# A change to a kernel

A Trainium2 kernel in raw Bass. Each change is traced through the code before it is run; then its result is given, and at the end why.

## The inputs

From the reference program:

~~~python
kernel_name = 'mk_adj_resnorm_d2_adj_r2_a6f018'
~~~

The reference program's inputs, by name, type and shape:

~~~text
x: float32 [16, 512, 128]
adj: float32 [512, 512]
L0_gnn_alpha_train: float32 [512]
L0_gnn_w: float32 [128, 128]
L0_gnn_d: float32 [128]
L0_gnn_fc_in_w: float32 [128, 128]
L0_gnn_fc_in_b: float32 [128]
L1_gnn_W1: float32 [256, 128]
L1_gnn_b1: float32 [256]
L1_gnn_g1: float32 [256]
L1_gnn_be1: float32 [256]
L1_gnn_W2: float32 [128, 256]
L1_gnn_b2: float32 [128]
L1_gnn_g2: float32 [128]
L1_gnn_be2: float32 [128]
~~~

## The kernel

This version passes the check below. Parts that the changes do not touch are left out, as marked.

~~~python
from contextlib import ExitStack
from math import comb
import concourse.bass as bass
from concourse import mybir
F32 = mybir.dt.float32
F16 = mybir.dt.float16
BF16 = mybir.dt.bfloat16
ALU = mybir.AluOpType
ACT = mybir.ActivationFunctionType
AX_X = mybir.AxisListType.X
EULER_STEPS = 8
DT = 1.0 / EULER_STEPS
EPS = 1e-5
X_SCALE = 2.0 ** 6
L_SCALE = 2.0 ** 10
C_SCALE = 2.0 ** 8
W_SCALE = 2.0 ** 8
G_SCALE = 2.0 ** 4
def resnorm_kernel(nc, x, adj, alpha, w, d, fc_w, fc_b, W1, b1, g1, be1, W2, b2, g2, be2, out):
    B, N, D = x.shape
    H = W1.shape[0]
    P = 128
    T = N // P
    HT = H // P
    GB = 4
    G = B // GB
    K3 = 3
    COEFS = EULER_STEPS + 1
    CW = D + 1
    NB = 8
    assert D == P and GB * P == N == 512 and K3 * K3 == COEFS and T == 4
    PLAN = ([("rows1", 7), ("m1_0", 1), ("wt", 0)] + [(f"m1_{t}", 1 + t) for t in range(1, T)] + [("r", 7), ("pow0", 2), ("pow1", 3)]
            + list(zip([f"m2_{t}" for t in range(T)], (0, 5, 6, 1)))
            + [("pow2", 4), ("rows2", 7), ("y1_0", 2), ("y1_1", 3), ("f0", 0), ("f1", 5), ("f2", 6),
# ... lines 35 to 41 stand in the diff
    Y_PLAN = [("p1a", 2), ("p4a", 0), ("p1b", 5), ("p4b", 7), ("p2a", 4), ("p2b", 3), ("p6a", 1), ("p7a", 6),
              ("p5a", 2), ("p6b", 5), ("p7b", 4), ("p3a", 3), ("p5b", 1), ("p3b", 6)]
    Y_READS = [("c11a", 2), ("c11b", 2), ("u2a", 1), ("u3a", 1), ("c21a", 1), ("c22a", 1), ("u2b", 1), ("u3b", 1),
               ("c21b", 1), ("c12a", 1), ("c22b", 1), ("c12b", 1)]
    Y_SPLIT = ["c11a", "c11b", "c21a", "c22a", "c21b", "c12a", "c22b", "c12b"]
    Y_LOW = {name: n + 1 - len(Y_SPLIT) for n, name in enumerate(Y_SPLIT)}
    BLOCKS = {"11": (0, 0), "12": (0, 1), "21": (1, 0), "22": (1, 1)}
    S2_ORDER = ("11", "12", "22", "21")
    S_BANK = {"c": {"11": 2, "12": 3, "22": 1, "21": 6}, "d": {"21": 0, "12": 2, "11": 5, "22": 3}}
    P_PLAN = {"c": [("p1c", 0), ("p2c", 2), ("p6c", 5), ("p7c", 4), ("p4c", 6), ("p5c", 7), ("p3c", 3)],
              "d": [("p1d", 4), ("p2d", 5), ("p6d", 6), ("p7d", 7), ("p4d", 0), ("p5d", 1), ("p3d", 2)]}
    G_PLAN = (Y_PLAN + list(zip([f"s2_{q}" for q in S2_ORDER], (0, 5, 4, 7))) + [("ec", 1)] + P_PLAN["c"]
              + P_PLAN["d"] + [("ed", 3)] + [(f"agg{b}", 4 + b) for b in range(GB)]
              + [(f"z{n}", n) for n in range(GB * HT)])
    G_READS = (Y_READS + [(f"s2_{q}", 1) for q in S2_ORDER]
# ... lines 57 to 59 left out
    G_BANK = dict(G_PLAN)
    G_NTH = {name: n + 1 for n, (name, _) in enumerate(G_PLAN)}
    G_READ = {name: sum(k for _, k in G_READS[:n + 1]) for n, (name, _) in enumerate(G_READS)}
    PER = len(G_PLAN)
    HALF = NB // 2
    V_S = len(Y_PLAN)
    SETUP = len(PLAN) - V_S
# ... lines 67 to 70 left out
    T_SCALE = 4.0
    CONSTS = 6
    STRIP = 32
    STACK = K3 * STRIP
# ... lines 75 to 81 left out
    Z_SCALE = W_SCALE * X_SCALE
    ctx = ExitStack()
    with ctx:
        def sb(name, shape, dt=F32):
            return ctx.enter_context(nc.sbuf_tensor(name, shape, dt))
        def sem(name):
            return ctx.enter_context(nc.semaphore(name))
        banks = ctx.enter_context(nc.psum_tensor("banks", [P, NB, 512], F32))
        def room(name, cols=512):
            return banks[:, BANK[name], 0:cols]
# ... lines 92 to 94 left out
        m_pow = sb("m_pow", [P, 3, 2, T, N], F16)
# ... lines 96 to 99 left out
        bias_step = sb("bias_step", [P, 2, 2, D])
        s2_x1 = sb("s2_x1", [P, 2, 2, GB, 2, D], F16)
        coef = sb("coef", [P, K3, 2, K3 * D], F16)
        bias = sb("bias", [P, K3, T, D])
        w1t = sb("w1t", [P, 2, H], F16)
        w2t = sb("w2t", [P, HT, D])
        ident = sb("ident", [P, P])
        ident16 = sb("ident16", [P, P], F16)
        ones = sb("ones", [P, P])
        sums16 = sb("sums16", [P, T, K3, STRIP], F16)
        scaled_ident = sb("scaled_ident", [P, P], F16)
        scaled_ones = sb("scaled_ones", [P, P], F16)
        pick = sb("pick", [P, 2, 2], F16)
        half = sb("half", [P, 2 * T])
        scratch = sb("scratch", [P, 16])
# ... lines 115 to 119 left out
        shift = sb("shift", [P, T, 2 * T])
# ... lines 121 to 123 left out
        bn_const = sb("bn_const", [P, 2, 3, HT])
        bnw = sb("bnw", [P, 6, HT])
        bn_in = sb("bn_in", [P, 3, HT])
        bn_in2 = sb("bn_in2", [P, 3])
# ... lines 128 to 142 left out
        def setup_view(cols):
            return place_view(next(n for n in range(3) if used[n] + cols <= QUARTER), cols)
# ... lines 145 to 147 left out
        l_split = quarter(1, 1).bitcast(F16).rearrange("p (h t m) -> p h t m", h=2, t=T)
        at_sb = quarter(0, 2).rearrange("p (t m) -> p t m", t=T)
# ... lines 150 to 152 left out
        m_win = [quarter(h, 3).bitcast(F16).rearrange("p (i h t m) -> p i h t m", i=4, h=2, t=2) for h in (1, 0)]
        l3_sum = quarter(0, 1).rearrange("p (t m) -> p t m", t=T)
# ... lines 155 to 161 stand in the diff
        wd_t = setup_view(D)
        w1_sb = setup_view(HT * D).rearrange("p (h d) -> p h d", h=HT)
        w2_sb = setup_view(H)
        dinv_row = setup_view(N)
        g_rows = setup_view(K3 * D // 2).bitcast(F16)
        u_rows = setup_view(N // 2).bitcast(F16)
        bias_cols = setup_view(K3 * STACK).rearrange("p (k r c) -> p k r c", k=K3, r=K3)
# ... lines 169 to 181 left out
        l3_win = x1_flat[:, 0].rearrange("p (i h k m) -> p i h k m", i=4, h=2, k=2)
        b_win = x1_flat[:, 1].rearrange("p (i h b t d) -> p i h b t d", i=4, h=2, b=2, t=2)
        b_win_flat = x1_flat[:, 1].rearrange("p (i h c) -> p i h c", i=4, h=2)
# ... lines 185 to 191 left out
        h_block = {q: s01[:, 0, n] for n, q in enumerate(BLOCKS)}
        t_block = {q: s01[:, 1, n] for n, q in enumerate(BLOCKS)}
        def split_block(q, h):
            i, j = BLOCKS[q]
            return s2_flat.rearrange("p (h i j c) -> p h i j c", h=2, i=2, j=2)[:, h, i, j]
# ... lines 197 to 199 left out
            return rows.unsqueeze(1).broadcast_to((P, 2, 2 * D))
        def bias_block(i, k):
# ... lines 202 to 209 stand in the diff
            k, j = {1: (0, 0), 3: (0, 1), 2: (1, 1), 4: (1, 0)}[i]
            return m_sum[p][:, 2 * k:2 * k + 2, j * (N // 2):(j + 1) * (N // 2)]
        X_SUMS = ((1, x_block(1, 1)), (3, x_block(1, 0)), (2, x_block(0, 0)), (4, x_block(0, 1)))
        X_PLACE = dict(X_SUMS)
        X_NTH = {i: n + 1 for n, (i, _) in enumerate(X_SUMS)}
# ... lines 215 to 229 left out
        x_loaded = sem("x_loaded")
# ... lines 231 to 233 left out
        bank_read = sem("bank_read")
# ... lines 235 to 248 left out
        ahat_f32 = sem("ahat_f32")
# ... lines 250 to 265 left out
        l3_whole = sem("l3_whole")
        l3_summed = sem("l3_summed")
        l3_hi = sem("l3_hi")
        l3_lo = sem("l3_lo")
# ... lines 270 to 275 stand in the diff
        u4_summed = sem("u4_summed")
        ln_stats = sem("ln_stats")
# ... lines 278 to 312 left out
        def _(sp):
# ... lines 314 to 322 left out
            for v in (fc_b, b1, g1, be1, b2, g2, be2):
                n = v.shape[0] // P
                sp.dma_start(rows2[at:at + n, :], v.rearrange("(r p) -> r p", p=P)).then_inc(rows_loaded, 16)
                at += n
            def transpose_x():
                sp.dma_start(x_feats.rearrange("p h t b n -> p (h t b) n"),
                             x_nodes[:, :, :, :, :].rearrange("p h t b d -> p (h t b d)"),
                             transpose=True).then_inc(x_transposed, 16)
            def save_x1(g):
                sp.wait_ge(x1_lo, g * T + T)
                sp.dma_start(x1_kept[g], s2_flat).then_inc(x1_saved, 16)
            sp.wait_ge(x_lo, 1)
# ... lines 335 to 340 stand in the diff
                save_x1(g - 1)
                transpose_x()
            save_x1(G - 1)
            sp.wait_ge(x1_saved, 16 * G)
            for g in range(G):
                sp.dma_start(x1_flat[:, g], x1_kept[g]).then_inc(x1_loaded, 16)
            for pair in range(PAIRS - 1):
                sp.wait_ge(fin_act, pair + 1)
                g, t = divmod(pair * 2, T)
                for j in range(2):
                    sp.dma_start(out_tiled[g, t + j], y_fin[:, pair % PLACES, j]).then_inc(stored[pair % PLACES], 16)
            sp.wait_ge(fin_act, PAIRS)
            sp.dma_start(out_tiled[G - 1, T - 2], y_fin[:, PLACES - 1, 0]).then_inc(last_stored, 16)
# ... lines 354 to 358 left out
        LN_ORDER = ("11", "21", "12", "22")
        L3_ORDER = (2, 3, 4, 1)
# ... lines 361 to 383 left out
        def _(pool):
# ... lines 385 to 393 left out
            def block_sums(p):
                b11, b12, b21, b22 = (m_block(p, i) for i in (1, 3, 4, 2))
# ... lines 396 to 416 left out
            def x1_low(n, q, nth):
                pool.wait_ge(x1_hi, nth + 1)
                pool.tensor_tensor(split_block(q, 1), h_block[q], split_block(q, 0),
                                   ALU.subtract).then_inc(x1_lo, 1)
            pool.wait_ge(act_read, act_nth["m2_whole_3"])
            block_sums(1)
            for i in range(1, 5):
# ... lines 424 to 456 stand in the diff
                pool.tensor_tensor(a22, a21, a22, ALU.add).then_inc(x_summed, 1)
                pool.wait_ge(x_summed, g * 4 - 3)
                pool.tensor_tensor(a21, a11, a21, ALU.subtract).then_inc(x_summed, 1)
                pool.wait_ge(x_summed, g * 4 - 2)
                pool.tensor_tensor(a11, a22, a11, ALU.subtract).then_inc(x_summed, 1)
                pool.wait_ge(x_summed, g * 4 - 1)
                pool.tensor_tensor(a12, a12, a11, ALU.subtract).then_inc(x_summed, 1)
            def y_low(name, g):
                pool.wait_ge(act_read, g * ACT_PER + (ACT_SETUP + act_nth_v[name]))
                pool.tensor_tensor(y_block(name, 1), halves(y_sum[name]), y_block(name, 0),
                                   ALU.subtract).then_inc(y_lo, 1)
            def group(g, first):
# ... lines 469 to 481 stand in the diff
                        x1_low(n - 1, LN_ORDER[n - 1], g * T + n - 1)
                x1_low(T - 1, LN_ORDER[T - 1], g * T + T - 1)
# ... lines 484 to 503 left out
        row_sum, col_sum, degree, dinv, diag_sum = (small[:, n, :] for n in (4, 7, 5, 6, 1))
# ... lines 505 to 510 left out
        def _(act):
# ... lines 512 to 518 left out
            def x_high():
                for ts in X_HALVES:
                    act.activation(x_nodes[:, 0, ts], x_raw[:, ts], ACT.Copy, scale=X_SCALE).then_inc(x_hi, 1)
# ... lines 522 to 555 left out
            for i in range(K3):
                take(f"c{i}", coef[:, i, 0, :], C_SCALE, K3 * D)
            act.wait_ge(matmuls_done, U["u"] + 1)
            act.activation(u_rows[0:STACK, :], room("u")[0:STACK, :], ACT.Identity, scale=1.0 / L_SCALE,
                           bias=first_row[0:STACK, :]).then_inc(act_read, 1)
            act.wait_ge(matmuls_done, U["g"] + 1)
            act.activation(g_rows[0:STACK, :], room("g", K3 * D)[0:STACK, :], ACT.Copy,
                           scale=X_SCALE).then_inc(act_read, 1)
# ... lines 564 to 569 stand in the diff
                    act.wait_ge(matmuls_done, u0 + G_NTH[v])
                    act.activation(dst, banks[:, G_BANK[v], :], ACT.Copy, scale=scale).then_inc(act_read, 1)
                def x_win_high(n):
                    i = X_ORDER[n]
                    act.wait_ge(x_summed, g * 4 + (X_NTH[i] - 4))
                    act.activation(x_win[:, 0, i - 1], X_PLACE[i], ACT.Copy, scale=X_SCALE).then_inc(x_win_hi, 1)
                def p1_out(y):
                    act.wait_ge(matmuls_done, u0 + G_NTH["p1" + y])
                    act.activation(y_p1[y], banks[:, G_BANK["p1" + y], :], ACT.Copy,
                                   scale=1.0 / L_SCALE).then_inc(act_read, 1)
                def y_high(name):
                    act.wait_ge(bank_read, u0 + G_READ[name])
                    act.activation(y_block(name, 0), halves(y_sum[name]), ACT.Copy).then_inc(act_read, 1)
# ... lines 583 to 589 left out
                    for name in Y_SPLIT:
                        y_high(name)
# ... lines 592 to 615 stand in the diff
                        row = h_block[q][:, r * D:(r + 1) * D]
                        ins = act.activation(row, row, ACT.Identity, scale=rstd[:, n, r:r + 1],
                                             bias=shift[:, n, r:r + 1])
# ... lines 619 to 628 stand in the diff
                        z = f"z{b * HT + h}"
                        act.wait_ge(bank_read if last else matmuls_done, u0 + (G_READ if last else G_NTH)[z])
                        act.activation(z_all[:, h, bass.ds(g * (GB * N) + b * N, N)], banks[:, G_BANK[z], :],
                                       ACT.Copy).then_inc(act_read, 1)
# ... lines 633 to 685 left out
        def _(dve):
            steps = [0]
            def step(ins):
                steps[0] += 1
                ins.then_inc(dve_step, 1)
                dve.wait_ge(dve_step, steps[0])
# ... lines 692 to 736 left out
            def degrees():
# ... lines 738 to 746 left out
                dve.tensor_tensor(degree, degree, diag_sum, ALU.subtract).then_inc(deg_ready, 1)
                for r in range(K3):
                    last = dve.tensor_scalar(sums16[:, :, r, 4], l_sum, 1.0 / L_SCALE, None, ALU.mult)
                step(last)
                for r in range(K3):
                    last = dve.scalar_tensor_tensor(sums16[:, :, r, 5], l_sum, 1.0 / L_SCALE, sums16[:, :, r, 4],
                                                    ALU.mult, ALU.subtract)
                last.then_inc(l_sums_ready, 1)
# ... lines 755 to 761 stand in the diff
                    last = dve.tensor_tensor(block_t, block_t, ident[:], ALU.add)
                step(last)
            def x_low(g):
                for n, ts in enumerate(X_HALVES):
                    dve.wait_ge(x_hi, g * 2 + (n + 1))
                    last = dve.scalar_tensor_tensor(x_nodes[:, 1, ts].rearrange("p t b d -> p (t b d)"),
                                                    x_raw[:, ts].rearrange("p t b d -> p (t b d)"), X_SCALE,
                                                    x_nodes[:, 0, ts].rearrange("p t b d -> p (t b d)"),
                                                    ALU.mult, ALU.subtract)
                last.then_inc(x_lo, 1)
# ... lines 772 to 833 left out
            for name, rows, strip, scale, cols in (("u", u_rows, 2, 1.0 / L_SCALE, N), ("g", g_rows, 1, X_SCALE, K3 * D)):
                part = slice(strip * STRIP, (strip + 1) * STRIP)
                dve.wait_ge(act_read, act_nth[name])
                dve.scalar_tensor_tensor(rows[part, :], room(name, cols)[part, :], scale, rows[part, :], ALU.mult,
                                         ALU.subtract).then_inc(bank_read, 1)
            dinv_blocks()
            for t in range(T):
                power(t, 2)
                dve.wait_ge(m_win_hi, 4 + t + 1)
# ... lines 843 to 861 stand in the diff
                for h, part in enumerate(parts):
                    last = dve.bn_aggr(bnmv[:, h, :], part[:, 0:EARLY].rearrange("p b s -> p (b s)"))
                step(last)
                dve.memset(place[..., 3:4], float(EARLY * N))
                dve.tensor_copy(place[..., 4:5], bnmv[:, 0:k, 0:1])
                step(dve.tensor_scalar(place[..., 5:6], bnmv[:, 0:k, 1:2], float(EARLY * N), None, ALU.mult))
            def aggregate(n, part):
                return dve.bn_aggr(bnmv[:, n, :], part.rearrange("p b s -> p (b s)")[:, EARLY * 6 - 3:B * 6])
            def group(g, first, last):
                u0 = g * PER + SETUP
                a0 = g * ACT_PER + ACT_SETUP
                if last:
                    dve.wait_ge(bank_read, u0)
# ... lines 875 to 918 left out
                    c12(1, "b")
                def add_bias(dst, product, i, k, scale):
# ... lines 921 to 934 stand in the diff
                def read(name):
                    dve.wait_ge(bank_read, u0 + G_READ[name])
                def first_sums(blocks, y, k, scale):
                    add_bias(blocks["12"], "p1" + y, 0, k, scale).then_inc(bank_read, 1)
                    read("p1" + y)
                    add_product(blocks["11"], "p2" + y, blocks["12"], scale).then_inc(bank_read, 1)
                def u2_sum(blocks, y, scale):
                    add_product(blocks["12"], "p6" + y, blocks["12"], scale).then_inc(bank_read, 1)
                def u3_sum(blocks, y, k, scale):
                    read("u2" + y)
                    dve.tensor_tensor(tile_rows(blocks["22"]), tile_rows(blocks["12"]),
                                      both_batches(bias_step[:, k].rearrange("p t d -> p (t d)")),
                                      ALU.add).then_inc(u2_stepped, 1)
                    dve.wait_ge(u2_stepped, g * 2 + (2 - k))
                    add_product(blocks["22"], "p7" + y, blocks["22"], scale).then_inc(bank_read, 1)
                def c21_sum(blocks, y, scale):
                    read("u3" + y)
                    add_product(blocks["21"], "p4" + y, blocks["22"], scale).then_inc(bank_read, 1)
                def u4_sum(blocks, y, scale):
                    add_product(blocks["12"], "p5" + y, blocks["12"], scale).then_inc(u4_summed, 1)
# ... lines 955 to 957 left out
                def layernorm(n, q, ready):
# ... lines 959 to 967 left out
                    dve.wait_ge(ln_mv, g * T + (n + 1))
                    dve.tensor_scalar(neg_mean[:, n, 0:GB], mv[:, n, 0:GB, 0], -1.0, None, ALU.mult)
# ... lines 970 to 1004 stand in the diff
                u2_sum(h_block, "d", scale)
                u3_sum(h_block, "d", 0, scale)
                c21_sum(h_block, "d", scale)
                layernorm(1, "21", "c21d")
                u4_sum(h_block, "d", scale)
                add_product(h_block["22"], "p5d", h_block["22"], scale).then_inc(bank_read, 1)
                c12_sum(h_block, "d", 0, scale)
                layernorm(2, "12", "c12d")
# ... lines 1013 to 1021 stand in the diff
                        z = f"z{b * HT + h}"
                        if last:
                            dve.wait_ge(matmuls_done, u0 + G_NTH[z])
# ... lines 1025 to 1118 left out
        def _(pe):
# ... lines 1120 to 1201 left out
            for n in range(K3):
                free(f"f{n}")
                for k in range(K3 * n + 1, min(K3 * n + K3, EULER_STEPS) + 1):
                    at = (k - 1) % K3 * CW
                    mm = pe.matmul(room(f"f{n}")[:, at:at + CW], r_pow[:, (k - 1) * D:k * D], coef_t[:, COEFS - 1, :],
# ... lines 1207 to 1210 left out
            for m in range(T):
                free(f"at_{m}")
                for t in range(T):
                    mm = pe.transpose(room(f"at_{m}")[:, t * P:(t + 1) * P], adj_sb[:, t, m * P:(m + 1) * P], ident[:])
# ... lines 1215 to 1219 left out
            for h in range(HT):
                mm = pe.transpose(room("w12")[:, (HT + h) * D:(HT + h + 1) * D], w2_sb[:, h * P:(h + 1) * P], ident[:])
# ... lines 1222 to 1225 left out
            for i in range(K3):
                free(f"c{i}")
                for k in range(K3):
                    mm = pe.transpose(room(f"c{i}")[:, k * D:(k + 1) * D], coef_t[:, 3 * k + i, 0:D], ident[:])
# ... lines 1230 to 1232 left out
            for k in range(T):
                for h in range(2):
                    mm = pe.matmul(room("u")[0:STACK, :], sums16[:, k].rearrange("p r c -> p (r c)"), m_pow[:, 0, h, k, :],
                                   start=(k == 0 and h == 0), stop=(k == T - 1 and h == 1))
            mm.then_inc(matmuls_done, 1)
            free("g")
            for k in range(K3):
                mm = pe.matmul(room("g")[0:STACK, k * D:(k + 1) * D], bias_cols[:, k].rearrange("p r c -> p (r c)"),
                               ident[:], start=True, stop=True)
            mm.then_inc(matmuls_done, 1)
            for m in range(T):
                free(f"m3_{m}")
                for k in range(T):
                    mm = power(f"m3_{m}", m, k, 2)
# ... lines 1247 to 1254 stand in the diff
                free(f"bias_{t}")
                pe.matmul(room(f"bias_{t}", K3 * D), u_rows[0:STACK, t * P:(t + 1) * P], g_rows[0:STACK, :],
                          start=True, stop=True).then_inc(matmuls_done, 1)
            def group(g, first):
                u0 = g * PER + SETUP
                def block_product(name, sta, mov):
                    dst = banks[:, G_BANK[name], :]
                    for b in range(2):
                        for k in range(2):
                            mm = product(dst[:, b * (N // 2):(b + 1) * (N // 2)], parts(lambda h: sta(h, k, b)),
                                         parts(lambda h: mov(h, k)), b == 0 and k == 0, b == 1 and k == 1)
                    mm.then_inc(matmuls_done, 1)
# ... lines 1267 to 1310 left out
                def s_block(q, k, b, alone):
                    i, j = BLOCKS[q]
                    for c, t in ((0, 0), (0, 1), (1, 0), (1, 1)):
                        at, n = 2 * c + t, 2 * i + t
                        for m in range(K3):
                            mm = product(banks[:, b, at * D:(at + 1) * D],
# ... lines 1317 to 1319 left out
                                         alone and at == 3 and m == K3 - 1)
                    return mm
                def free_bank(b):
                    if first:
                        pe.wait_ge(bank_read, LAST_IN[b] + 1)
# ... lines 1325 to 1330 stand in the diff
                        pe.wait_ge(bank_read, U["y2_3"] + 1)
                    else:
                        pe.wait_ge(y_lo, g * len(Y_SPLIT) + Y_LOW["c" + q[::-1] + "b"])
                    s_block(q, 2, G_BANK["s2_" + q], True).then_inc(matmuls_done, 1)
                if not first:
                    pe.wait_ge(y_lo, g * len(Y_SPLIT) + Y_LOW["c12b"])
                for q in ("11", "12", "22", "21"):
                    free_bank(S_BANK["c"][q])
                    mm = s_block(q, 1, S_BANK["c"][q], q == "22")
                    if q == "22":
                        mm.then_inc(matmuls_done, 1)
                def l3_product(name, alone, sta, mov):
                    dst = banks[:, G_BANK[name], :].rearrange("p (b t d) -> p b t d", b=2, t=2)
                    for t in range(2):
                        for k in range(2):
                            mm = product(dst[:, :, t, :], parts(lambda h: sta(h, k, t)),
                                         parts(lambda h: mov(h, k)), alone and t == 0 and k == 0, t == 1 and k == 1)
                    mm.then_inc(matmuls_done, 1)
                def l3_of(i, j):
                    return lambda h, k, t: m_pow[:, 2, h, 2 * j + k, (2 * i + t) * P:(2 * i + t + 1) * P]
                def l3_sum_of(n):
                    return lambda h, k, t: l3_win[:, n - 1, h, k, t * P:(t + 1) * P]
                def b_of(i, j):
                    return lambda h, k: s2_x1[:, h, i, 2 * j:2 * j + 2, k, :]
                def b_sum_of(n):
                    return lambda h, k: b_win[:, n - 1, h, :, k, :]
# ... lines 1357 to 1375 stand in the diff
                    s_block(q, 0, S_BANK["d"][q], False)
                pe.wait_ge(b_lo, g * 6 + 4)
                after(H_FREED[G_BANK["p1d"]])
                l3_product("p1d", True, l3_of(0, 0), b_of(0, 0))
# ... lines 1380 to 1392 stand in the diff
                after(H_FREED[G_BANK["ed"]])
                s_block("22", 0, G_BANK["ed"], True).then_inc(matmuls_done, 1)
                pe.wait_ge(ahat_lo, T)
                for j in range(2):
                    bs = (2 * j, 2 * j + 1)
                    for i in range(2):
                        nth = g * T + (LN_ORDER.index(f"{i + 1}{j + 1}") + 1)
                        pe.wait_ge(x1_hi, nth)
# ... lines 1401 to 1408 left out
                        for b in bs:
                            for k in (2 * i, 2 * i + 1):
                                mm = pe.matmul(banks[:, G_BANK[f"agg{b}"], :], s2_x1[:, 1, i, b, k % 2, :], ahat[:, 0, k, :],
# ... lines 1412 to 1431 left out
            for n in range(B):
# ... lines 1433 to 1435 left out
                for h in range(HT):
# ... lines 1437 to 1440 left out
                    mm = pe.matmul(banks[:, (HALF + n) % NB, :], w2t[:, h, :],
# ... lines 1442 to 1448 left out
            def add_out(n, b, terms):
                c, at = n // T * 2 + b // 2, b % 2 * N + n % T * P
                for h, k in terms:
                    mm = pe.matmul(out_place(n, b), o_split[:, c, h, at:at + P], gain_diag[:, k, :], start=False,
# ... lines 1453 to 1529 left out
~~~

## The check

Each version is built for the chip and then run in the instruction-level simulator with its race detector on. The run must end, and the outputs must be finite and agree with the reference within bounds. A version can fail by a data race, a semaphore race, a deadlock, NaN or inf, wrong values, a read of memory that it has not written, or a refusal by the build. The simulator fills memory that was never written with NaN and refuses most reads of bytes that still belong to an earlier tile.

## Change 1, to the kernel above

~~~diff
--- before.py
+++ after.py
@@ -35,7 +35,7 @@
                ("y1_2", 1), ("y1_3", 7), ("at_0", 4), ("at_1", 2), ("at_2", 3), ("at_3", 0), ("w12", 5),
                ("y2_0", 6), ("y2_1", 1), ("y2_2", 7), ("y2_3", 4), ("c0", 2), ("c1", 3), ("c2", 0), ("u", 1), ("g", 2),
                ("m3_0", 0), ("m3_1", 2), ("m3_2", 5), ("m3_3", 4), ("dinv", 6)]
-            + list(zip([f"bias_{t}" for t in range(T)], (7, 3, 1, 6))))
+            + list(zip([f"bias_{t}" for t in range(T)], (7, 3, 1, 5))))
     U = {name: n for n, (name, _) in enumerate(PLAN)}
     BANK = dict(PLAN)
     FORMER = {name: max([m for m in range(n) if PLAN[m][1] == b], default=None) for n, (name, b) in enumerate(PLAN)}
@@ -155,7 +155,7 @@
         coef_t = setup_view(COEFS * CW).rearrange("p (j c) -> p j c", j=COEFS)
         forced = setup_view(EULER_STEPS * CW).rearrange("p (j c) -> p j c", j=EULER_STEPS)
         r_pow = early_view(EULER_STEPS * D)
-        dinv_diag = setup_view(T * P).rearrange("p (t m) -> p t m", t=T)
+        dinv_diag = setup_view(T * P).bitcast(F16).rearrange("p (h t m) -> p h t m", h=2, t=T)
         adj_diag = setup_view(T * P).rearrange("p (t m) -> p t m", t=T)
         w_sb = setup_view(D)
         w_t = setup_view(D)
@@ -202,8 +202,10 @@
             return both_batches(bias[:, k, 2 * i:2 * i + 2, :].rearrange("p t d -> p (t d)"))
         def l3_block(i, j):
             return l3_sum[:, 2 * j:2 * j + 2, i * (N // 2):(i + 1) * (N // 2)]
-        L3_PLACE = {1: l3_block(1, 1), 3: l3_block(1, 0), 2: l3_block(0, 0), 4: l3_block(0, 1)}
-        B_SUMS = ((1, "11"), (3, "12"), (2, "22"), (4, "21"))
+        L3_PLACE = {3: l3_block(0, 0), 1: l3_block(1, 0), 2: l3_block(1, 1), 4: l3_block(0, 1)}
+        B_SUMS = ((2, "22"), (3, "12"), (4, "21"), (1, "11"))
+        B_PLACE = dict(B_SUMS)
+        B_SPLIT = ("11", "21", "22")
         def x_block(i, j):
             return x_raw[:, 2 * j:2 * j + 2, 2 * i:2 * i + 2, :]
         def m_block(p, i):
@@ -270,6 +272,8 @@
         b_hi = sem("b_hi")
         b_lo = sem("b_lo")
         b_summed = sem("b_summed")
+        bias_out = sem("bias_out")
+        bias_stepped = sem("bias_stepped")
         b_win_hi = sem("b_win_hi")
         b_win_lo = sem("b_win_lo")
         u2_stepped = sem("u2_stepped")
@@ -335,6 +339,7 @@
             transpose_x()
             for g in range(1, G):
                 sp.wait_ge(b_win_lo, g * 8)
+                sp.wait_ge(b_lo, g * 6)
                 for b in range(GB):
                     sp.dma_start(x_raw[:, :, b, :], x_tiled[g * GB + b]).then_inc(x_loaded, 16)
                 sp.wait_ge(x_lo, g + 1)
@@ -424,33 +429,18 @@
                 pool.wait_ge(m_win_hi, i)
                 pool.tensor_tensor(m_win[0][:, i - 1, 1], m_block(0, i), m_win[0][:, i - 1, 0],
                                    ALU.subtract).then_inc(m_win_lo, 1)
-            pool.wait_ge(bank_read, U["m3_3"] + 1)
-            for t in range(T):
-                pool.tensor_tensor(l3_sum[:, t], m_pow[:, 2, 0, t, :], m_pow[:, 2, 1, t, :], ALU.add).then_inc(l3_whole, 1)
-            a11, a12, a21, a22 = (L3_PLACE[i] for i in (2, 4, 3, 1))
+            a11, a21, a22, a12 = (L3_PLACE[i] for i in (3, 1, 2, 4))
+            pool.wait_ge(l3_whole, T // 2)
+            pool.tensor_tensor(a11, a11, a21, ALU.subtract).then_inc(l3_summed, 1)
             pool.wait_ge(l3_whole, T)
-            pool.tensor_tensor(a22, a21, a22, ALU.add).then_inc(l3_summed, 1)
+            pool.tensor_tensor(a21, a21, a22, ALU.add).then_inc(l3_summed, 1)
             pool.wait_ge(l3_summed, 1)
-            pool.tensor_tensor(a21, a11, a21, ALU.subtract).then_inc(l3_summed, 1)
-            pool.wait_ge(l3_summed, 2)
-            pool.tensor_tensor(a11, a22, a11, ALU.subtract).then_inc(l3_summed, 1)
+            pool.tensor_tensor(a22, a22, a11, ALU.subtract).then_inc(l3_summed, 1)
             pool.wait_ge(l3_summed, 3)
-            pool.tensor_tensor(a12, a12, a11, ALU.subtract).then_inc(l3_summed, 1)
-            def b_sums(g, blocks, k, ready):
-                b11, b12, b21, b22 = (blocks[q] for q in ("11", "12", "21", "22"))
-                u0, n, m = g * PER + SETUP, g * 8 + 4 * k, g * 6 + 3 * k
-                pool.wait_ge(bank_read, u0 + G_READ[ready[0]])
-                pool.wait_ge(b_lo, m + 1)
-                pool.tensor_tensor(b11, b12, b11, ALU.subtract).then_inc(b_summed, 1)
-                pool.wait_ge(bank_read, u0 + G_READ[ready[1]])
-                pool.wait_ge(b_summed, n + 1)
-                pool.tensor_tensor(b12, b22, b12, ALU.subtract).then_inc(b_summed, 1)
-                pool.wait_ge(b_lo, m + 2 + k)
-                pool.wait_ge(b_summed, n + 2)
-                pool.tensor_tensor(b22, b22, b11, ALU.subtract).then_inc(b_summed, 1)
-                pool.wait_ge(b_lo, m + 3)
-                pool.wait_ge(b_summed, n + 3)
-                pool.tensor_tensor(b21, b21, b22, ALU.subtract).then_inc(b_summed, 1)
+            pool.tensor_tensor(a12, a12, a22, ALU.subtract).then_inc(l3_summed, 1)
+            def block_low(blocks, q, nth):
+                pool.wait_ge(b_hi, nth)
+                pool.tensor_tensor(split_block(q, 1), blocks[q], split_block(q, 0), ALU.subtract).then_inc(b_lo, 1)
             def x_sums(g):
                 a11, a12, a21, a22 = (X_PLACE[i] for i in (2, 4, 3, 1))
                 pool.wait_ge(x_lo, g + 1)
@@ -469,13 +459,17 @@
                 if not first:
                     for name in Y_SPLIT:
                         y_low(name, g)
-                b_sums(g, h_block, 0, ("s2_12", "s2_22"))
+                for n, q in enumerate(B_SPLIT):
+                    block_low(h_block, q, g * 6 + (n + 1))
                 if first:
                     for t in range(T):
                         pool.wait_ge(ahat_hi, t + 1)
                         pool.tensor_tensor(ahat[:, 1, t, :], at_sb[:, t, :], ahat[:, 0, t, :],
                                            ALU.subtract).then_inc(ahat_lo, 1)
-                b_sums(g, t_block, 1, ("c12c", "c12c"))
+                for n, q in enumerate(B_SPLIT):
+                    if n == 2:
+                        pool.wait_ge(b_win_lo, g * 8 + 8)
+                    block_low(t_block, q, g * 6 + (n + 4))
                 for n, q in enumerate(LN_ORDER):
                     layernorm_columns(n, g * T + n)
                     if n:
@@ -564,6 +558,13 @@
             block_sums_high(1)
             for t in range(T):
                 take(f"m3_{t}", m_pow[:, 2, 0, t, :], 1.0 / L_SCALE)
+                act.wait_ge(bank_read, U[f"m3_{t}"] + 1)
+                act.activation(l3_sum[:, t], room(f"m3_{t}"), ACT.Copy, scale=1.0 / L_SCALE).then_inc(l3_whole, 1)
+            for t in range(T):
+                act.wait_ge(matmuls_done, U[f"bias_{t}"] + 1)
+                act.activation(bias[:, 0, t, :], room(f"bias_{t}", D), ACT.Copy)
+                act.activation(bias[:, 1:K3, t, :], room(f"bias_{t}", K3 * D)[:, D:K3 * D].rearrange(
+                    "p (k d) -> p k d", k=2), ACT.Copy, scale=1.0 / T_SCALE).then_inc(bias_out, 1)
             def group(g, first, last):
                 u0 = g * PER + SETUP
                 def hi_of(v, dst, scale):
@@ -592,24 +593,28 @@
                 def block_high(blocks, q, ready):
                     act.wait_ge(bank_read, u0 + G_READ[ready])
                     act.activation(split_block(q, 0), blocks[q], ACT.Copy).then_inc(b_hi, 1)
-                def b_win_high(blocks, k):
-                    for n, (i, q) in enumerate(B_SUMS):
-                        act.wait_ge(b_summed, g * 8 + (4 * k + n + 1))
-                        act.activation(b_win_flat[:, i - 1, 0], blocks[q], ACT.Copy).then_inc(b_win_hi, 1)
-                for q in ("11", "22", "21"):
-                    block_high(h_block, q, "s2_" + q)
+                def b_win_high(places, i, nth):
+                    act.wait_ge(b_summed, g * 8 + nth)
+                    act.activation(b_win_flat[:, i - 1, 0], places[B_PLACE[i]], ACT.Copy).then_inc(b_win_hi, 1)
+                block_high(h_block, "11", "s2_11")
+                b_win_high(t_block, 2, 2)
+                b_win_high(t_block, 3, 3)
+                block_high(h_block, "21", "s2_21")
+                b_win_high(t_block, 4, 4)
+                b_win_high(t_block, 1, 1)
+                block_high(h_block, "22", "s2_22")
                 if first:
+                    for i in L3_ORDER:
+                        act.wait_ge(l3_summed, 4)
+                        act.activation(l3_win[:, i - 1, 0], L3_PLACE[i], ACT.Copy).then_inc(l3_hi, 1)
                     for t in range(T):
                         act.wait_ge(ahat_f32, t + 1)
                         act.activation(ahat[:, 0, t, :], at_sb[:, t, :], ACT.Copy).then_inc(ahat_hi, 1)
-                    for n, i in enumerate(L3_ORDER):
-                        act.wait_ge(l3_summed, 4)
-                        act.activation(l3_win[:, i - 1, 0], L3_PLACE[i], ACT.Copy).then_inc(l3_hi, 1)
-                b_win_high(h_block, 0)
                 block_high(t_block, "11", "c11c")
                 block_high(t_block, "21", "c21c")
+                for i, nth in ((2, 6), (3, 7), (4, 8), (1, 5)):
+                    b_win_high(h_block, i, nth)
                 block_high(t_block, "22", "c12c")
-                b_win_high(t_block, 1)
                 for n, q in enumerate(LN_ORDER):
                     act.wait_ge(ln_shift, g * T + (n + 1))
                     for r in range(GB):
@@ -619,10 +624,10 @@
                     ins.then_inc(x1_ready, 1)
                     act.wait_ge(x1_ready, g * T + (n + 1))
                     act.activation(split_block(q, 0), h_block[q], ACT.Copy).then_inc(x1_hi, 1)
-                if not last:
-                    act.wait_ge(x_loaded, g * (16 * GB) + 32 * GB)
-                    x_high()
                 for b in range(GB):
+                    if b == 2 and not last:
+                        act.wait_ge(x_loaded, g * (16 * GB) + 32 * GB)
+                        x_high()
                     hi_of(f"agg{b}", agg[:, b, 0, :], 1.0 / L_SCALE)
                 for b in range(GB):
                     for h in range(HT):
@@ -755,7 +760,11 @@
             def dinv_blocks():
                 dve.wait_ge(dinv_ready, 1)
                 for t in range(T):
-                    last = dve.tensor_scalar(dinv_diag[:, t, :], ident[:], dinv[:, t:t + 1], None, ALU.mult)
+                    last = dve.tensor_scalar(dinv_diag[:, 0, t, :], ident[:], dinv[:, t:t + 1], None, ALU.mult)
+                step(last)
+                for t in range(T):
+                    last = dve.scalar_tensor_tensor(dinv_diag[:, 1, t, :], ident[:], dinv[:, t:t + 1],
+                                                    dinv_diag[:, 0, t, :], ALU.mult, ALU.subtract)
                 last.then_inc(diag_ready, 1)
                 for t in range(T):
                     block_t = at_sb[:, t, t * P:(t + 1) * P]
@@ -843,19 +852,18 @@
                 dve.tensor_tensor(m_win[1][:, t, 1], m_block(1, t + 1), m_win[1][:, t, 0],
                                   ALU.subtract).then_inc(m_win_lo2, 1)
             dve.wait_ge(matmuls_done, U["dinv"] + 1)
-            dve.tensor_scalar(dinv_row, room("dinv"), L_SCALE, None, ALU.mult).then_inc(bank_read, 1)
-            for t in range(T):
-                dve.wait_ge(matmuls_done, U[f"bias_{t}"] + 1)
-                dve.tensor_copy(bias[:, 0, t, :], room(f"bias_{t}", D))
-                dve.tensor_scalar(bias[:, 1:K3, t, :], room(f"bias_{t}", K3 * D)[:, D:K3 * D].rearrange(
-                    "p (k d) -> p k d", k=2), 1.0 / T_SCALE, None, ALU.mult).then_inc(bank_read, 1)
-            for n, (gain, shift) in enumerate(((bn_in[:, 1, :], bn_in[:, 2, :]), (bn_in2[:, 1:2], bn_in2[:, 2:3]))):
-                for k, (v, scale) in enumerate(((gain, (X_SCALE, G_SCALE * Z_SCALE)[n]), (gain, X_SCALE * Z_SCALE), (shift, X_SCALE))):
-                    last = dve.tensor_scalar(bn_const[:, n, k, 0:v.shape[1]], v, scale, None, ALU.mult)
-            step(last)
-            dve.wait_ge(bank_read, U["bias_3"] + 1)
-            step(dve.tensor_tensor(bias_step[:, :, :, :].rearrange("p k t d -> p k (t d)"), bias[:, 0:2, 2:4, :].rearrange(
-                "p k t d -> p k (t d)"), bias[:, 0:2, 0:2, :].rearrange("p k t d -> p k (t d)"), ALU.subtract))
+            dve.tensor_scalar(dinv_row, room("dinv"), L_SCALE / G_SCALE, None, ALU.mult).then_inc(bank_read, 1)
+            for t in range(T):
+                dve.wait_ge(bias_out, t + 1)
+                dve.memset(scratch[:, 4 + t:5 + t], 0.0).then_inc(bank_read, 1)
+            dve.tensor_tensor(bias_step[:, :, :, :].rearrange("p k t d -> p k (t d)"), bias[:, 0:2, 2:4, :].rearrange(
+                "p k t d -> p k (t d)"), bias[:, 0:2, 0:2, :].rearrange("p k t d -> p k (t d)"),
+                ALU.subtract).then_inc(bias_stepped, 1)
+            def bn_constants():
+                for n, (gain, shift) in enumerate(((bn_in[:, 1, :], bn_in[:, 2, :]), (bn_in2[:, 1:2], bn_in2[:, 2:3]))):
+                    for k, (v, scale) in enumerate(((gain, (X_SCALE, G_SCALE * Z_SCALE)[n]), (gain, X_SCALE * Z_SCALE), (shift, X_SCALE))):
+                        last = dve.tensor_scalar(bn_const[:, n, k, 0:v.shape[1]], v, scale, None, ALU.mult)
+                step(last)
             dve.wait_ge(m_win_lo, 4)
             def early_aggregate(parts, place):
                 k = len(parts)
@@ -921,14 +929,16 @@
                     dve.wait_ge(matmuls_done, u0 + G_NTH[product])
                     return dve.scalar_tensor_tensor(tile_rows(dst), tile_rows(banks[:, G_BANK[product], :]), scale,
                                                     bias_block(i, k), ALU.mult, ALU.add)
-                def block_low(blocks, q, nth):
-                    dve.wait_ge(b_hi, g * 6 + nth)
-                    dve.tensor_tensor(split_block(q, 1), blocks[q], split_block(q, 0),
-                                      ALU.subtract).then_inc(b_lo, 1)
-                def b_win_low(blocks, k):
+                def b_sum(places, blocks, i, nth):
+                    b, a = {1: (blocks["12"], blocks["11"]), 2: (blocks["22"], places["11"]),
+                            3: (blocks["22"], blocks["12"]), 4: (blocks["21"], places["22"])}[i]
+                    if i in (2, 4):
+                        dve.wait_ge(b_summed, g * 8 + (nth - (1 if i == 2 else 2)))
+                    dve.tensor_tensor(places[B_PLACE[i]], b, a, ALU.subtract).then_inc(b_summed, 1)
+                def b_win_low(places, k):
                     for n, (i, q) in enumerate(B_SUMS):
                         dve.wait_ge(b_win_hi, g * 8 + (4 * k + n + 1))
-                        dve.tensor_tensor(b_win_flat[:, i - 1, 1], blocks[q], b_win_flat[:, i - 1, 0],
+                        dve.tensor_tensor(b_win_flat[:, i - 1, 1], places[q], b_win_flat[:, i - 1, 0],
                                           ALU.subtract).then_inc(b_win_lo, 1)
                 def s2_out(q):
                     add_bias(h_block[q], "s2_" + q, BLOCKS[q][0], 2, 1.0 / (T_SCALE * C_SCALE)).then_inc(bank_read, 1)
@@ -970,35 +980,42 @@
                     dve.tensor_scalar(var[:, n, 0:GB], mv[:, n, 0:GB, 1], X_SCALE ** -2, EPS,
                                       ALU.mult, ALU.add).then_inc(ln_var, 1)
                 s2_out("11")
-                block_low(h_block, "11", 1)
                 s2_out("12")
+                read("s2_12")
+                b_sum(t_block, h_block, 1, 1)
                 s2_out("22")
-                block_low(h_block, "22", 2)
+                read("s2_22")
+                b_sum(t_block, h_block, 2, 2)
+                b_sum(t_block, h_block, 3, 3)
                 s2_out("21")
-                block_low(h_block, "21", 3)
+                read("s2_21")
+                b_sum(t_block, h_block, 4, 4)
+                b_win_low(t_block, 0)
                 if first:
-                    for t in range(T):
-                        dve.scalar_tensor_tensor(at_sb[:, t, :], at_sb[:, t, :], dinv[:, t:t + 1], dinv_row,
-                                                 ALU.mult, ALU.mult).then_inc(ahat_f32, 1)
                     for n, i in enumerate(L3_ORDER):
                         dve.wait_ge(l3_hi, n + 1)
                         dve.tensor_tensor(l3_win[:, i - 1, 1], L3_PLACE[i], l3_win[:, i - 1, 0],
                                           ALU.subtract).then_inc(l3_lo, 1)
-                b_win_low(h_block, 0)
+                    for t in range(T):
+                        dve.scalar_tensor_tensor(at_sb[:, t, :], at_sb[:, t, :], dinv[:, t:t + 1], dinv_row,
+                                                 ALU.mult, ALU.mult).then_inc(ahat_f32, 1)
+                    dve.wait_ge(bias_stepped, 1)
                 scale = 1.0 / (T_SCALE * C_SCALE)
                 first_sums(t_block, "c", 1, scale)
                 u2_sum(t_block, "c", scale)
-                block_low(t_block, "11", 4)
                 u3_sum(t_block, "c", 1, scale)
                 c21_sum(t_block, "c", scale)
                 add_product(t_block["22"], "ec", t_block["22"], scale).then_inc(bank_read, 1)
-                block_low(t_block, "21", 5)
                 u4_sum(t_block, "c", scale)
                 read("vc")
                 add_product(t_block["22"], "p5c", t_block["22"], scale).then_inc(bank_read, 1)
                 c12_sum(t_block, "c", 1, scale)
-                block_low(t_block, "22", 6)
-                b_win_low(t_block, 1)
+                read("c12c")
+                b_sum(h_block, t_block, 1, 5)
+                b_sum(h_block, t_block, 2, 6)
+                b_sum(h_block, t_block, 3, 7)
+                b_sum(h_block, t_block, 4, 8)
+                b_win_low(h_block, 1)
                 scale = 1.0 / C_SCALE
                 first_sums(h_block, "d", 0, scale)
                 layernorm(0, "11", "c11d")
@@ -1013,9 +1030,11 @@
                 read("vd")
                 add_product(h_block["22"], "ed", h_block["22"], scale).then_inc(bank_read, 1)
                 layernorm(3, "22", "c22d")
-                if not last:
-                    x_low(g + 1)
+                if first:
+                    bn_constants()
                 for b in range(GB):
+                    if b == 2 and not last:
+                        x_low(g + 1)
                     low(f"agg{b}", agg[:, b, 0, :], agg[:, b, 1, :], 1.0 / L_SCALE)
                 for b in range(GB):
                     for h in range(HT):
@@ -1247,8 +1266,9 @@
                 mm.then_inc(matmuls_done, 1)
             free("dinv")
             pe.wait_ge(diag_ready, 1)
-            for t in range(T):
-                mm = pe.matmul(room("dinv")[:, t * P:(t + 1) * P], ones[:], dinv_diag[:, t, :], start=True, stop=True)
+            for h in range(2):
+                mm = pe.matmul(room("dinv"), scaled_ones[:], dinv_diag[:, h].rearrange("p t m -> p (t m)"),
+                               start=(h == 0), stop=(h == 1))
             mm.then_inc(matmuls_done, 1)
             pe.wait_ge(bank_read, U["g"] + 1)
             for t in range(T):
@@ -1325,6 +1345,8 @@
                     else:
                         after(S_FREED[b])
                 pe.wait_ge(x_transposed, g * 16 + 16)
+                if first:
+                    pe.wait_ge(l3_whole, T)
                 for q in S2_ORDER:
                     free_bank(G_BANK["s2_" + q])
                     if first:
@@ -1357,19 +1379,22 @@
                 pe.wait_ge(bank_read, u0 + G_READ["s2_11"])
                 pe.wait_ge(b_lo, g * 6 + 1)
                 l3_product("p1c", True, l3_of(0, 0), b_of(0, 0))
-                pe.wait_ge(b_lo, g * 6 + 3)
+                pe.wait_ge(b_lo, g * 6 + 2)
                 l3_product("p2c", False, l3_of(0, 1), b_of(1, 0))
                 if first:
                     pe.wait_ge(l3_lo, 4)
                 after("s2_12")
-                pe.wait_ge(b_win_lo, g * 8 + 3)
+                pe.wait_ge(b_win_lo, g * 8 + 1)
                 l3_product("p6c", True, l3_sum_of(2), b_sum_of(2))
                 after("s2_22")
+                pe.wait_ge(b_win_lo, g * 8 + 2)
                 l3_product("p7c", True, l3_sum_of(3), b_sum_of(3))
-                pe.wait_ge(b_win_lo, g * 8 + 4)
+                pe.wait_ge(b_win_lo, g * 8 + 3)
                 l3_product("p4c", False, l3_of(1, 1), b_sum_of(4))
                 after("s2_21")
+                pe.wait_ge(b_win_lo, g * 8 + 4)
                 l3_product("p5c", True, l3_sum_of(1), b_sum_of(1))
+                pe.wait_ge(b_lo, g * 6 + 3)
                 l3_product("p3c", False, l3_sum_of(4), b_of(1, 1))
                 for q in ("21", "12", "11"):
                     after(H_FREED[S_BANK["d"][q]])
@@ -1380,13 +1405,15 @@
                 pe.wait_ge(b_lo, g * 6 + 5)
                 l3_product("p2d", False, l3_of(0, 1), b_of(1, 0))
                 after(H_FREED[G_BANK["p6d"]])
-                pe.wait_ge(b_win_lo, g * 8 + 7)
+                pe.wait_ge(b_win_lo, g * 8 + 5)
                 l3_product("p6d", True, l3_sum_of(2), b_sum_of(2))
                 after(H_FREED[G_BANK["p7d"]])
+                pe.wait_ge(b_win_lo, g * 8 + 6)
                 l3_product("p7d", True, l3_sum_of(3), b_sum_of(3))
-                pe.wait_ge(b_win_lo, g * 8 + 8)
+                pe.wait_ge(b_win_lo, g * 8 + 7)
                 l3_product("p4d", False, l3_of(1, 1), b_sum_of(4))
                 after(H_FREED[G_BANK["p5d"]])
+                pe.wait_ge(b_win_lo, g * 8 + 8)
                 l3_product("p5d", True, l3_sum_of(1), b_sum_of(1))
                 pe.wait_ge(b_lo, g * 6 + 6)
                 l3_product("p3d", False, l3_sum_of(4), b_of(1, 1))
~~~

### Trace

**1. Hunks in order.**
- PLAN: bias_3 moves from bank 6 to bank 5.
- `dinv_diag` becomes an F16 high/low pair of the same byte size.
- `L3_PLACE` and `B_SUMS` are permuted; `B_PLACE` and `B_SPLIT` are new.
- Semaphores `bias_out` and `bias_stepped` are new.
- SP adds a wait on `b_lo`.
- Pool: the l3 whole sums leave, the l3 differences are reordered, and block sums are replaced by `block_low`.
- ACT: evacuates `l3_sum` and the biases from PSUM; the group split order changes; `x_high` moves between agg1 and agg2.
- DVE: dinv high and low, a `dinv_row` scale with `/ G_SCALE`, memsets that count `bank_read`, `b_sum`, and a later `bn_constants`.
- PE: dinv as two F16 matmuls, a wait on `l3_whole`, and new `b_lo` and `b_win_lo` thresholds.

**2. dinv operands.** `dinv_diag` has T*P fp32 columns, 512 words. Bitcast to F16 this is 1024 = 2*4*128, so the shape fits. PE multiplies `scaled_ones[:]` (F16) by 512 columns for h = 0 and 1, with start on the first, into one 2 KiB bank. That is legal. The high write is stepped before the low read, and `diag_ready` sits on the last low write. The fill of `scaled_ones` is left out; `L_SCALE / G_SCALE` suits a fill of G_SCALE, so nothing printed speaks against it.

**3. l3 algebra on Pool.** `l3_block(i, j)` takes tiles 2j..2j+1 and column half i. a11 and a21 therefore lie in tiles 0 and 1, and `l3_whole >= T // 2` covers them. a11 becomes A11-A21 (sum 3). a21 becomes A21+A22 (sum 1) after `l3_whole >= 4`. a22 becomes A22-(A11-A21), which is sum 1 minus A11, as sum 2 should be. a12 becomes A12 minus sum 2 after `l3_summed >= 3`. All four ops work partition by partition, so each Q7 core touches only its own rows. ACT waits for all 4 before the splits. The values agree.

**4. Block sums.** DVE computes T1 = b12-b11, T2 = b22-T1 with the wait at nth-1 = 1, T3 = b22-b12, and T4 = b21-T2 with the wait at 2. For the second half the nths are 5..8 and the waits are 5 and 6. In group 1 the base is 8, so T2 waits for 9 and T4 for 10. `B_SUMS` gives the low order 2, 3, 4, 1, so `b_win_lo` 1..4 mean sums 2, 3, 4, 1. PE waits 1 for p6c (sum 2), 2 for p7c (sum 3), 3 for p4c (sum 4), 4 for p5c. The d half uses 5..8 alike. ACT takes t_block in the order 2, 3, 4, 1, so `b_win_hi` counts match.

Could t_block be overwritten too early? `first_sums(t_block...)` follows `b_win_low(t_block, 0)`, whose waits on `b_win_hi` come after ACT's reads. Could h_block be overwritten while Pool still reads it? DVE's second sums follow c12c. p3c waited for `b_lo` g*6+3, and DVE waits for that product before c12c can be complete. Ordered.

**5. Cycle check in the group.** ACT does h "11", sums 2 and 3, h "21", sums 4 and 1, h "22". DVE's s2_22 precedes sums 2 and 3, and s2_21 precedes sum 4. In this stretch DVE waits on ACT first in `b_win_low(t_block, 0)`, after every `b_summed` increment that these ACT steps need. In the first group ACT's l3 highs need only Pool, and its ahat highs need DVE's `ahat_f32`, which follows the l3 lows. No cycle appears. Pool's wait on `b_win_lo` g*8+8 needs DVE and ACT: ACT's window highs come before t "22", and DVE's b_win_low needs no Pool low. p3d needs `b_lo` 6, later. No cycle there.

**6. Bias evacuation.** ACT reads the bias banks and signals `bias_out` t+1. DVE waits for it, then increments `bank_read` through a `scratch` memset, which keeps SETUP's count of four. `bias_step` is written after `bias_out >= 4`, so all biases are in. `bias_stepped` is waited for before the c sums of the first group. This part is ordered.

**7. Who still reads a setup bank after its `bank_read` count?** The new ACT lines per t are:
`take(f"m3_{t}", ...)`, `act.wait_ge(bank_read, U[f"m3_{t}"] + 1)`, `act.activation(l3_sum[:, t], room(f"m3_{t}"), ...).then_inc(l3_whole, 1)`.
The second PSUM read therefore begins after DVE has counted that bank as read. The `bank_read` count no longer means the bank is free. For t = 0, 1, 2, 3 the banks are 0, 2, 5, 4. Which later writers enter them? In the group, PE now has `pe.wait_ge(l3_whole, T)` before the S2 products, so those writes are closed. The remaining setup writers after m3_3 are dinv (6) and the biases (7, 3, 1, 5). Banks 6, 7, 3 and 1 hold no m3 product. Bank 5 does: it is m3_2's, and hunk 1 has just put bias_3 there.

**8. Following bias_3.** PE's printed lines are `pe.wait_ge(bank_read, U["g"] + 1)`, then per t `free(f"bias_{t}")` and the matmul. FORMER for bias_3 is now the index of m3_2. The body of `free` is left out, but the FORMER table names only that prior user, and the diff does not touch `free`. With a `bank_read` wait it becomes `bank_read >= U["m3_2"] + 1`, exactly the value ACT waits for before its second read of bank 5.

By hand: DVE's low pass over m3_2 increments `bank_read`. ACT wakes and reads 512 columns of bank 5. PE wakes on the same increment and writes 384 columns of bank 5 with start set.

Does anything else put the ACT read first? The read increments only `l3_whole`, third increment, and PE waits on that only in the group, after the bias matmuls. A wait on `act_read` inside `free` would see m3_2's take, issued before the second read, so it would not cover it. m3_3's DVE pass would cover it, because ACT's take of m3_3 follows the l3 read on ACT's queue; yet bias_3 does not depend on m3_3 being read. Bank 6 had dinv as former, read after m3_3 by DVE, and would have carried that order.

Could the earlier bias waits carry it? The formers of banks 7, 3 and 1 are y2_2, c1 and u, all before m3. `diag_ready` comes from `dinv_blocks()`, before DVE's power passes. PE reaches bias_3 with no edge from the ACT read.

**9. Effect.** The Trainium skill's PSUM page says a TensorE write and a ScalarE read in one bank and quadrant at once raise a collision, and that the chip does not arbitrate. Even apart in time, the read could see bias products instead of the cubed matrix in `l3_sum[:, 2]`.

**10. Forecast.** The arithmetic, counts and group waits agree. The fault is bias_3 in bank 5 against ACT's late read of m3_2: both are released by the same `bank_read` value and nothing orders them. The race detector is expected to report this in setup, before any wrong value could reach an output. What remains in doubt is only the unprinted body of `free`.

Verdict before the run: it fails with a data race (chance of passing: 9 in 100).

### Result

The version failed with a data race.

~~~text
PsumBankConflict: PSUM bank conflict (core 0): PE WRITE(banks) and the earlier Activation READ(banks) both use PSUM bank 5, partitions 0-31, and nothing orders them: the earlier instruction is Activation instruction #59 and engine PE is only synchronized with Activation instructions through #58.
Prior Instruction I-571 : ACT Activation wait:S[bank_read]>=39 out=[dt.float32@z_all_set+3072:[[16384, 128], [1, 512]]] in=[dt.float32@banks_set+2560:[[4096, 128], [1, 512]], 0, 0.0009765625, 0] func=ActivationFunctionType.Copy  update:S[l3_whole]++1
Current Instruction I-2890 :  PE Matmult wait:S[bank_read]>=39 out=[dt.float32@banks_set+2560:[[4096, 128], [1, 384]]] in=[dt.float16@z_all_set+26112:[[32768, 96], [1, 384]], dt.float16@z_all_set+26880:[[32768, 96], [1, 128]]] start_tensor_calc=True stop_tensor_calc=True tile_size=(128, 128) tile_position=(0, 0)  update:S[matmuls_done]++1
~~~

## Trying a fix

Steps 7 and 8 found this fault. Activation #59, the Copy incrementing `l3_whole`, and the PE Matmult for bias_3 both wait for `bank_read` >= 39 and meet in bank 5. A repair can make bias_3 wait for the third `l3_whole` increment; this keeps the new bank.

~~~diff
--- before.py
+++ after.py
@@ -1274,4 +1274,6 @@
             for t in range(T):
                 free(f"bias_{t}")
+                if t == T - 1:
+                    pe.wait_ge(l3_whole, T - 1)
                 pe.matmul(room(f"bias_{t}", K3 * D), u_rows[0:STACK, t * P:(t + 1) * P], g_rows[0:STACK, :],
                           start=True, stop=True).then_inc(matmuls_done, 1)
~~~

The third `l3_whole` increment is attached to the read of bank 5, so bias_3 now follows it. The fourth comes later on the same ACT queue and cannot race with this wait. No cycle is expected, since ACT's m3 copies need no bias product. Banks 0, 2 and 4 are covered by the group's wait for T. The remaining risk is a second fault in the many group changes, or reuse of the storage of `scratch` or `l3_sum` in left-out lines. Chance of passing: 77 in 100.

The patched version failed with a data race.

~~~text
RaceCondition: Single-core race (core 0)
WRITE(s01) without proper synchronization with prior op READ(s01) which is DVE instruction #167, but this WRITE is only synchronized with DVE instructions through #165.
Prior Instruction I-1453 : DVE TensorTensor wait:S[b_win_hi]>=2 out=[dt.float16@x1_all_set+6656:[[16384, 128], [1, 512]]] in=[dt.float32@s01_set+2560:[[4096, 128], [1, 512]], dt.float16@x1_all_set+6144:[[16384, 128], [1, 512]]] op=AluOpType.subtract  update:S[b_win_lo]++1
[cut]
~~~

### A second try, on top of the first

The first fault no longer shows; a second one that it hid now does. DVE #167 is the group-0 low pass for sum 3: it waits `b_win_hi` >= 2 and reads s01+2560, which is `t_block["12"]`. The writer is cut off the message; it is likely `first_sums(t_block, "c", ...)`, which writes that block next. ACT's `l3_hi` follows its wait for `b_summed` 4, so through it DVE knows its own work up to `b_sum` 4, likely #165; #166 and #167 are the next two low passes. The change set this off by placing the sums in `t_block`, which the following c sums overwrite. The d half repeats the slip with `b_win_low(h_block, 1)` and `first_sums(h_block, "d", ...)`. Both need the low passes complete, so one wait at the end of `b_win_low` serves both.

~~~diff
--- before.py
+++ after.py
@@ -941,4 +941,5 @@
                         dve.tensor_tensor(b_win_flat[:, i - 1, 1], places[q], b_win_flat[:, i - 1, 0],
                                           ALU.subtract).then_inc(b_win_lo, 1)
+                    dve.wait_ge(b_win_lo, g * 8 + (4 * k + 4))
                 def s2_out(q):
                     add_bias(h_block[q], "s2_" + q, BLOCKS[q][0], 2, 1.0 / (T_SCALE * C_SCALE)).then_inc(bank_read, 1)
~~~

The wait counts exactly the four passes just issued: `g * 8 + 4` for the first half and `g * 8 + 8` for the second. All are DVE's own and precede it, so it adds no cycle, and later increments follow the wait. It covers the sums in both block sets before they are overwritten. What remains is that the writer's name is cut, and that later reuse of `s01`, `x_raw` or the moved `x_high` may hide a third fault. Chance of passing: 70 in 100.

The patched version passed the check.

The pass confirms both waits together, with bias_3 still in bank 5; the second wait was not tested alone, and the patched version was not run on a chip. It cures the reported orders but adds more than needed: writing "12" needs only the sum-3 low pass, and "11" the sum-1 pass. The wait could stand in `first_sums`, before each write. The writer's name is cut from the second message; that it is `first_sums` is read from the code, and the pass agrees with it.

## Why change 1 failed

The first rule is the PSUM skill page's: two engines may not use one bank and quadrant at once, and the chip does not arbitrate. Before the change ACT had no second read of an m3 bank: Pool summed the `m_pow` halves in SBUF, and bias_3 sat in bank 6.

The second rule is the race detector's: an engine's program order alone does not always order its write after its own earlier read. With the writer taken to be DVE's, the message asks for a wait that covers the read's completion. Not every such pair needs one: Pool's second l3 difference overwrites `a21`, which the first reads, with no wait on `l3_summed` between them, and the version that has it passed. What is printed does not settle what sets the two cases apart. Before the change Pool formed the window sums in place, so the low passes read `h_block` while the c sums wrote `t_block`, and the reverse for the d half.

A chip can be harmed by the first fault: by that page a TensorE write that overlaps a ScalarE read in time raises `PSUM_COLLISION`, and the read mostly returns wrong data. Even apart in time, the read could take bias products (not run). For the second, nothing shown here establishes harm on a chip.

The trace in hindsight. The forecast named the fault that the first run reported; steps 7 and 8 decided it. Its statement that the group waits agree was wrong. Step 4 asked whether `t_block` could be overwritten too early, but checked only ACT's reads. DVE's own low passes read the same blocks, and no wait covered them before `first_sums`.

One side claim in step 5 is false: "DVE's b_win_low needs no Pool low". The second b_win_low follows the c sums, whose products p1c, p2c and p3c wait for `b_lo` g*6+1, g*6+2 and g*6+3. Pool issues those lows before its wait on g*8+8, so still no cycle.

Step 8 rested on the left-out body of `free` and on the left-out DVE low pass. The first message settles the value that bias_3 waits for. Step 2's fill of `scaled_ones` was a guess at a left-out line; the pass of the patched version, with values inside the bounds, supports it.

To carry over. When a change adds a second reader of a PSUM bank after the increment that marks the bank as read, or moves a product into such a bank, list every later writer of the bank and check that its waits cover the new read too, directly or through another engine. When it moves results into another buffer, do the same for that buffer's next writer, and count readers on the writer's own engine too.
